# A change to a kernel

A Trainium2 kernel in raw Bass for eight cores. Each change is traced through the code before it is run; then its result is given, and at the end why.

## The inputs

From the reference program:

~~~python
kernel_name = 'mk_adj_resnorm_d2_adj_r2_c2de1d'
~~~

The reference program's inputs, by name, type and shape, before any split over the cores:

~~~text
x: float32 [128, 64, 512]
adj: float32 [64, 64]
L0_gnn_W_lang: float32 [512, 512]
L0_gnn_W_grav: float32 [512, 512]
L0_gnn_W_V: float32 [512, 512]
L0_gnn_W_O: float32 [512, 512]
L0_gnn_gate_logit: float32 []
L0_gnn_log_sigma: float32 []
L1_gnn_bias: float32 [512]
~~~

## The kernel

This version passes the check below. Parts that the changes do not touch are left out, as marked.

~~~python
from contextlib import ExitStack
import concourse.bass as bass
from concourse import mybir
CORES = 8
GRAPHS, NODES, DIM = 128, 64, 512
PART = 128
TOKENS = GRAPHS * NODES // CORES
BLOCK = 512
NB = TOKENS // BLOCK
TPB = BLOCK // PART
TILES = TOKENS // PART
DC = DIM // PART
SQUARE = 32
QUADRANTS = PART // SQUARE
WARM_UP = 8
SMALL_COLS = 2 * NODES + 2
EPS = 1e-8
LN_EPS = 1e-5
LANG, GRAV = 0, 1
Z_FILLS = 2 * DC
M_FILL = NB * Z_FILLS
Y_FILL = M_FILL + DC
OUT_ON_DVE = (7,)
OUT_ON_ACT = tuple(t for t in range(TILES) if t not in OUT_ON_DVE)
STORED_BY_ACT = (6,)
WHOLE_TILES = (6, 7)
LANG_STEPS = ("TURN_A TURN_B SUM_1 SUM_2 SUM_3 SUM_4 SUM_5 SUM_6 SUM_7 SUM WHOLE_A WHOLE DIAG SQ SQ_MAX POSITIVE TURNED "
              "ROWS COLS DEG DEG_MAX DEG_INV FACTOR SCALED").split()
GRAV_STEPS = ("TURN_A TURN_B SUM_1 SUM_2 SUM_3 SUM_4 SUM_5 SUM_6 SUM_7 SUM WHOLE_A WHOLE DIAG SQ TURNED ROWS DIST MASKED "
              "DEG DEG_MAX DEG_INV FACTOR SCALED").split()
K_STEPS = "K_SUM K_TURNED".split()
def build(nc, x, xT, w_langT, w_gravT, w_v, w_oT, small, bias, out):
    fp32, fp32r = mybir.dt.float32, mybir.dt.float32r
    ALU, ACT, AX = mybir.AluOpType, mybir.ActivationFunctionType, mybir.AxisListType
    x_blk = x.rearrange("(s t p) d -> s p t d", t=TPB, p=PART)
    out_tile = out.rearrange("(t p) d -> t p d", p=PART)
    with ExitStack() as ctx:
        def sb(name, shape, dt=fp32):
            return ctx.enter_context(nc.sbuf_tensor(name, shape, dt))
        def sem(name):
            return ctx.enter_context(nc.semaphore(name))
        stage = [sb(f"stage{n}", [PART, DC, DIM]) for n in range(4)]
        lang_raw, hT_raw0, grav_raw, hT_raw1 = stage
        v_raw, o_raw = lang_raw, hT_raw0
        x_in = [grav_raw, hT_raw1]
        o_blk = [v_raw, o_raw]
        def split_pair(name):
            return sb(f"{name}_hi", [PART, DC, DIM], fp32r), sb(f"{name}_lo", [PART, DC, DIM], fp32r)
        lang_hi, lang_lo = split_pair("lang")
        grav_hi, grav_lo = split_pair("grav")
        v_hi, v_lo = split_pair("v")
        o_hi, o_lo = split_pair("o")
        hT_split = [split_pair(f"hT{b}") for b in range(NB)]
        hT_hi, hT_lo = [p[0] for p in hT_split], [p[1] for p in hT_split]
# ... lines 55 to 63 left out
        S = [sb(f"S{w}", [PART, TPB, NODES]) for w in range(2)]
        D = [sb(f"D{w}", [PART, TPB, NODES]) for w in range(2)]
        scale_turned = [sb(f"scale_turned{w}", [PART, TPB, SQUARE]) for w in range(2)]
        scale_cols = [sb(f"scale_cols{w}", [PART, TPB, NODES]) for w in range(2)]
        K = sb("K", [PART, TPB, NODES])
        K_turned = sb("K_turned", [PART, TPB, NODES])
        KT = sb("KT", [PART, TPB, PART])
# ... lines 71 to 95 left out
        ring = [ctx.enter_context(nc.psum_tensor(f"ring{b}", [PART, BLOCK], fp32)) for b in range(4)]
        gram = [ctx.enter_context(nc.psum_tensor(f"gram{w}", [PART, TPB, 2, PART], fp32)) for w in range(2)]
        gram_bank = [gram[w][:, 2 * p:2 * p + 2, :, :].rearrange("p t l n -> p (t l n)")
                     for w in range(2) for p in range(2)]
        mix_bank = gram_bank + [ring[0][:, :], ring[1][:, :]] + gram_bank[:2]
        attend_bank = [ring[2][:, :], ring[3][:, :]]
        def fill_bank(n):
            if n in (DC, DC + 1):
                return gram_bank[2 + n - DC]
            if n >= Y_FILL:
                return ring[(n - Y_FILL) % 2][:, :]
            return ring[n % 4][:, :]
        def bank_before(n):
            earlier = [m for m in range(n) if m not in (DC, DC + 1) and m % 4 == n % 4]
            return earlier[-1]
        lang_loaded = [sem(f"lang_loaded{c}") for c in range(DC)]
        hT0_loaded = [sem(f"hT0_loaded{c}") for c in range(DC)]
        grav_loaded = [sem(f"grav_loaded{c}") for c in range(DC)]
        hT1_loaded = [sem(f"hT1_loaded{c}") for c in range(DC)]
        v_loaded = [sem(f"v_loaded{c}") for c in range(DC)]
        o_loaded = [sem(f"o_loaded{c}") for c in range(DC)]
        small_loaded = sem("small_loaded")
# ... lines 118 to 127 left out
        filled = sem("filled")
        taken_hi = sem("taken_hi")
        taken_lo = sem("taken_lo")
# ... lines 131 to 161 left out
        GRAV_HI = (2, 6, 7, 8)
        HT0_LO = (2, 5, 7, 9)
        GRAV_LO = (3, 10, 11, 12)
        NEG_C_DONE, SCALARS_DONE = 2, 4
        POOL_CONSTANTS, MASK_DONE, W1_DONE = 3, 6, 8
        def z_number(b, w, j):
            return b * Z_FILLS + w * DC + j
        def gram_number(b, w):
            return 2 * b + w
        def lang_at(b, name):
            return len(LANG_STEPS) * b + LANG_STEPS.index(name) + 1
        def grav_at(b, name):
            return len(GRAV_STEPS) * b + GRAV_STEPS.index(name) + 1
        def k_at(b, name):
            return len(K_STEPS) * b + K_STEPS.index(name) + 1
        def low_square(q, m):
            dst = KT[q * SQUARE:(q + 1) * SQUARE, :, m * SQUARE:(m + 1) * SQUARE]
            src = K_turned[m * SQUARE:(m + 1) * SQUARE, :, q % 2 * SQUARE:(q % 2 + 1) * SQUARE]
            return dst, src
        def scale_square(w, q, m):
            dst = scale_cols[w][q * SQUARE:(q + 1) * SQUARE, :, m % 2 * SQUARE:(m % 2 + 1) * SQUARE]
            return dst, scale_turned[w][m * SQUARE:(m + 1) * SQUARE, :, :]
        block = ctx.enter_context(nc.Block())
        @block.sync
        def _(sp):
            def load_first(c):
                sp.dma_start(lang_raw[:, c, :], w_langT[c * PART:(c + 1) * PART, :]).then_inc(lang_loaded[c], 16)
                sp.dma_start(hT_raw0[:, c, :], xT[0, c]).then_inc(hT0_loaded[c], 16)
            def load_grav(c):
                sp.dma_start(grav_raw[:, c, :], w_gravT[c * PART:(c + 1) * PART, :]).then_inc(grav_loaded[c], 16)
# ... lines 192 to 200 left out
            for c in range(DC):
                sp.dma_start(hT_raw1[:, c, :], xT[1, c]).then_inc(hT1_loaded[c], 16)
            sp.wait_ge(split_lo, LANG_HT0)
            for c in range(DC):
                sp.dma_start(v_raw[:, c, :], w_v[c * PART:(c + 1) * PART, :]).then_inc(v_loaded[c], 16)
                sp.dma_start(o_raw[:, c, :], w_oT[c * PART:(c + 1) * PART, :]).then_inc(o_loaded[c], 16)
            sp.wait_ge(split_lo, GRAV_SPLIT)
# ... lines 208 to 221 left out
        def _(pe):
            def three_pass(dst, terms, done):
                last = None
                for n, (a_hi, a_lo, b_hi, b_lo) in enumerate(terms):
                    pe.matmul(dst, a_hi, b_hi, start=n == 0, stop=False)
                    pe.matmul(dst, a_hi, b_lo, start=False, stop=False)
                    last = pe.matmul(dst, a_lo, b_hi, start=False, stop=n == len(terms) - 1)
                last.then_inc(done, 1)
            def z_fill(b, w, j):
                n = z_number(b, w, j)
                w_hi, w_lo = ((lang_hi, lang_lo), (grav_hi, grav_lo))[w]
                if n not in (DC, DC + 1):
                    pe.wait_ge(taken_lo, bank_before(n) + 1)
                sl = slice(j * PART, (j + 1) * PART)
                begun = n in (DC, DC + 1)
                for k in range(1 if begun else 0, DC):
                    if b == 0 and j == 0:
                        pe.wait_ge(split_lo, GRAV_LO[k])
                    if b == 1 and w == 0 and j == 0:
                        pe.wait_ge(split_lo_pool, k + 1)
                    pe.matmul(fill_bank(n), w_hi[:, k, sl], hT_hi[b][:, k, :], start=k == 0, stop=False)
                    pe.matmul(fill_bank(n), w_hi[:, k, sl], hT_lo[b][:, k, :], start=False, stop=False)
                    last = pe.matmul(fill_bank(n), w_lo[:, k, sl], hT_hi[b][:, k, :], start=False, stop=k == DC - 1)
                last.then_inc(filled, 1)
            def gram_fill(b, w):
                if b == 0 and w == GRAV:
                    pe.wait_ge(taken_lo, DC + 2)
                if b > 0 and w == LANG:
                    pe.wait_ge(lang_step, lang_at(b - 1, "WHOLE"))
                if b > 0 and w == GRAV:
                    pe.wait_ge(grav_step, grav_at(b - 1, "WHOLE"))
                for k in range(DC):
                    pe.wait_ge(taken_lo, z_number(b, w, k) + 1)
                    for t in range(TPB):
                        sl = slice(t * PART, (t + 1) * PART)
                        last = pe.matmul(gram[w][:, t, :, :], zT[:, k, w, 0, sl], zT[:, k, w, :, sl],
                                         start=k == 0 and t % 2 == 0, stop=k == DC - 1, skip_group_check=True)
                last.then_inc(gram_filled, 1)
            def m_fill(i):
                n = M_FILL + i
                pe.wait_ge(taken_lo, n - DC + 1)
                if i == 0:
                    pe.wait_ge(split_lo_pool, 3 * DC)
                sl = slice(i * PART, (i + 1) * PART)
                three_pass(fill_bank(n), [(v_hi[:, k, sl], v_lo[:, k, sl], o_hi[:, k, :], o_lo[:, k, :])
                                          for k in range(DC)], filled)
            def y_fill(t):
                n = Y_FILL + t
                if t >= 2:
                    pe.wait_ge(taken_lo, n - 1)
                b, sl = t // TPB, slice(t % TPB * PART, (t % TPB + 1) * PART)
                for c in range(DC):
                    if t == 0:
                        pe.wait_ge(taken_lo, M_FILL + max(c + 1, 2))
                    pe.matmul(fill_bank(n), hT_hi[b][:, c, sl], M_hi[:, c, :], start=c == 0, stop=False)
                    pe.matmul(fill_bank(n), hT_hi[b][:, c, sl], M_lo[:, c, :], start=False, stop=False)
                    last = pe.matmul(fill_bank(n), hT_lo[b][:, c, sl], M_hi[:, c, :], start=False, stop=c == DC - 1)
                last.then_inc(filled, 1)
            def attend(t):
# ... lines 281 to 289 left out
                pe.wait_ge(kt_lo_ready, b + 1)
                pe.wait_ge(taken_lo, Y_FILL + t + 1)
                pe.matmul(dst, KT_hi[b][:, c, :], y_hi[t], start=False, stop=False, skip_group_check=True)
                pe.matmul(dst, KT_hi[b][:, c, :], y_lo[t], start=False, stop=False, skip_group_check=True)
# ... lines 294 to 310 left out
            def first_z():
                for k in range(DC):
                    pe.wait_ge(lang_hi_ready, k + 1)
                    pe.wait_ge(split_hi, HT0_HI[k])
                    for j in range(DC):
                        sl = slice(j * PART, (j + 1) * PART)
                        pe.matmul(fill_bank(j), lang_hi[:, k, sl], hT_hi[0][:, k, :], start=k == 0, stop=False)
                    pe.wait_ge(split_lo, HT0_LO[k])
                    for j in range(DC):
                        sl = slice(j * PART, (j + 1) * PART)
                        pe.matmul(fill_bank(j), lang_hi[:, k, sl], hT_lo[0][:, k, :], start=False, stop=False)
                        last = pe.matmul(fill_bank(j), lang_lo[:, k, sl], hT_hi[0][:, k, :], start=False, stop=k == DC - 1)
                        if k == DC - 1:
                            last.then_inc(filled, 1)
                    if k == 0:
                        pe.wait_ge(split_lo, GRAV_LO[0])
                        for j in range(2):
                            bank, sl = fill_bank(z_number(0, GRAV, j)), slice(j * PART, (j + 1) * PART)
                            pe.matmul(bank, grav_hi[:, 0, sl], hT_hi[0][:, 0, :], start=True, stop=False)
                            pe.matmul(bank, grav_hi[:, 0, sl], hT_lo[0][:, 0, :], start=False, stop=False)
                            pe.matmul(bank, grav_lo[:, 0, sl], hT_hi[0][:, 0, :], start=False, stop=False)
            pe.wait_ge(pool_setup, 1)
            for n in range(WARM_UP):
                pe.matmul(ring[0][:, 0:PART], KT[:, 0, :], KT[:, 0, :], start=True, stop=True)
            first_z()
            z_fill(0, GRAV, 0)
            z_fill(0, GRAV, 1)
            gram_fill(0, LANG)
            z_fill(0, GRAV, 2)
            z_fill(0, GRAV, 3)
            z_fill(1, LANG, 0)
            gram_fill(0, GRAV)
            z_fill(1, LANG, 1)
            z_fill(1, LANG, 2)
            z_fill(1, LANG, 3)
            z_fill(1, GRAV, 0)
            gram_fill(1, LANG)
# ... lines 348 to 380 left out
        def _(act):
            def split(raw, hi, c, loaded):
                act.wait_ge(loaded, 16)
                act.activation(hi[:, c, :], raw[:, c, :], ACT.Copy).then_inc(split_hi, 1)
            def take(n, dst):
                act.wait_ge(filled, n + 1)
                act.activation(dst, fill_bank(n), ACT.Copy).then_inc(taken_hi, 1)
            def take_z(b, w, j):
                if b > 0 and j == 0:
                    act.wait_ge(gram_filled, gram_number(b - 1, w) + 1)
                take(z_number(b, w, j), zT[:, j, w, 0, :])
            def take_m(i):
                take(M_FILL + i, M_hi[:, i, :])
            def take_y(t):
                if t == 0:
                    act.wait_ge(gram_filled, 2 * NB)
                take(Y_FILL + t, o[t] if t in WHOLE_TILES else y_hi[t])
            def scale_squares(b, w):
                if w == LANG:
                    act.wait_ge(lang_step, lang_at(b, "TURNED"))
                else:
                    act.wait_ge(grav_step, grav_at(b, "TURNED"))
                for q in range(QUADRANTS):
                    dst, src = scale_square(w, q, q)
                    act.activation(dst, src, ACT.Copy).then_inc(scale_own[w], 1)
            def exponentials(b):
                if b == 0:
                    act.wait_ge(dve_setup, NEG_C_DONE)
                act.wait_ge(grav_step, grav_at(b, "DIST"))
                act.activation(S[GRAV][:, :, :], S[GRAV][:, :, :], ACT.Exp, scale=neg_c[:, 0:1]).then_inc(exp_ready, 1)
            def kt_squares(b):
                if b > 0:
                    act.wait_ge(kt_lo_ready, b)
                act.wait_ge(k_step, k_at(b, "K_TURNED"))
                for q in range(QUADRANTS):
                    dst, src = low_square(q, q)
                    act.activation(dst, src, ACT.Copy).then_inc(kt_diag, 1)
            def kt_high(b):
                act.wait_ge(kt_diag, QUADRANTS * (b + 1))
                act.wait_ge(kt_off, QUADRANTS * (b + 1))
                act.activation(KT_hi[b][:, :, :], KT[:, :, :], ACT.Copy).then_inc(kt_hi_ready, 1)
            def seed_x(t):
                if t % TPB == 0:
                    act.wait_ge(x_loaded[t // TPB], 16)
                if t < 2:
                    act.wait_ge(taken_lo, M_FILL + DC - 2 + t + 1)
                else:
                    act.wait_ge(h1_lo_ready, t - 1)
                act.activation(attend_bank[t % 2], x_tile[t], ACT.Copy).then_inc(x_seeded, 1)
            def seed_bias(t):
                if t == 0:
                    act.wait_ge(bias_loaded, 16)
                    act.wait_ge(lang_step, lang_at(1, "WHOLE"))
                elif t == 2:
                    act.wait_ge(grav_step, grav_at(1, "WHOLE"))
                elif t in (4, 5) and t + 2 not in WHOLE_TILES:
                    act.wait_ge(taken_lo, Y_FILL + t + 3)
                elif t in (4, 5):
                    act.wait_ge(taken_hi, Y_FILL + t + 3)
                elif t >= 6:
                    act.wait_ge(out_ready, OUT_ON_ACT.index(t - 6) + 1)
                act.activation(mix_bank[t], bias_b[:, :], ACT.Copy).then_inc(bias_seeded, 1)
            def h1_high(t):
                dst = o[t] if t in WHOLE_TILES else h1_hi[t]
                act.wait_ge(negated[0], t + 1)
                act.activation(dst, attend_bank[t % 2], ACT.Identity, bias=neg_m[0][:, t:t + 1])\
                    .then_inc(h1_hi_ready, 1)
            def w1_high(t):
                if t == 0:
                    act.wait_ge(pool_setup, W1_DONE)
                dst = W1_whole[:, WHOLE_TILES.index(t), :] if t in WHOLE_TILES else W1_hi[:, t, :]
                act.wait_ge(ln_step[0], t + 1)
                act.activation(dst, W1[:, :], ACT.Copy, scale=rstd[0][:, t:t + 1]).then_inc(w1_hi_ready, 1)
            def out_tile_norm(t):
                act.wait_ge(shifted, t + 1)
                act.activation(o[t], mix_bank[t], ACT.Identity, bias=shift[:, t:t + 1],
                               scale=rstd[1][:, t:t + 1]).then_inc(out_ready, 1)
            def store_tile(t):
                act.wait_ge(out_ready, OUT_ON_ACT.index(t) + 1)
                act.dma_start(out_tile[t], o[t]).then_inc(out_stored, 16)
            def gate_exponentials():
                act.wait_ge(small_loaded, 16)
                act.activation(wtmp[:, 0:1], gate_in, ACT.Exp, scale=-1.0).then_inc(exps_ready, 1)
                act.activation(wtmp[:, 1:2], sigma_in, ACT.Exp, scale=-2.0).then_inc(exps_ready, 1)
# ... lines 465 to 469 left out
            split(grav_raw, grav_hi, 1, grav_loaded[1])
            split(grav_raw, grav_hi, 2, grav_loaded[2])
            gate_exponentials()
            split(grav_raw, grav_hi, 3, grav_loaded[3])
            split(hT_raw1, hT_hi[1], 0, hT1_loaded[0])
            split(hT_raw1, hT_hi[1], 1, hT1_loaded[1])
            take_z(0, LANG, 0)
            take_z(0, LANG, 1)
            take_z(0, LANG, 2)
            take_z(0, LANG, 3)
            split(hT_raw1, hT_hi[1], 2, hT1_loaded[2])
            split(hT_raw1, hT_hi[1], 3, hT1_loaded[3])
            take_z(0, GRAV, 0)
            split(v_raw, v_hi, 0, v_loaded[0])
            split(o_raw, o_hi, 0, o_loaded[0])
            take_z(0, GRAV, 1)
            split(v_raw, v_hi, 1, v_loaded[1])
            split(o_raw, o_hi, 1, o_loaded[1])
            split(v_raw, v_hi, 2, v_loaded[2])
            split(o_raw, o_hi, 2, o_loaded[2])
            split(v_raw, v_hi, 3, v_loaded[3])
            take_z(0, GRAV, 2)
            split(o_raw, o_hi, 3, o_loaded[3])
            take_z(0, GRAV, 3)
            take_z(1, LANG, 0)
            scale_squares(0, LANG)
            take_z(1, LANG, 1)
            take_z(1, LANG, 2)
            take_z(1, LANG, 3)
            scale_squares(0, GRAV)
            exponentials(0)
            take_z(1, GRAV, 0)
            take_z(1, GRAV, 1)
            kt_squares(0)
            kt_high(0)
            take_z(1, GRAV, 2)
            take_z(1, GRAV, 3)
            take_m(0)
            seed_bias(0)
            seed_bias(1)
            take_m(1)
            take_m(2)
            seed_bias(2)
            seed_bias(3)
            seed_x(0)
            scale_squares(1, GRAV)
            take_m(3)
            scale_squares(1, LANG)
            take_y(0)
            seed_x(1)
            exponentials(1)
            take_y(1)
            h1_high(0)
            w1_high(0)
            take_y(2)
            seed_x(2)
            h1_high(1)
            take_y(3)
            w1_high(1)
            seed_x(3)
            kt_squares(1)
            kt_high(1)
            h1_high(2)
            take_y(4)
            w1_high(2)
            seed_x(4)
            h1_high(3)
            take_y(5)
            w1_high(3)
            seed_x(5)
            h1_high(4)
            w1_high(4)
            take_y(6)
            seed_x(6)
            seed_bias(4)
            out_tile_norm(0)
            h1_high(5)
            w1_high(5)
            out_tile_norm(1)
            seed_x(7)
            take_y(7)
            seed_bias(5)
            seed_bias(6)
# ... lines 553 to 564 left out
        def _(dve):
            def lang_high(c):
                dve.wait_ge(lang_loaded[c], 16)
                dve.tensor_copy(lang_hi[:, c, :], lang_raw[:, c, :]).then_inc(lang_hi_ready, 1)
            def lang_low(c):
                dve.wait_ge(lang_hi_ready, c + 1)
                dve.tensor_tensor(lang_lo[:, c, :], lang_raw[:, c, :], lang_hi[:, c, :].bitcast(fp32), ALU.subtract)\
                    .then_inc(split_lo, 1)
            def split(raw, hi, lo, c, n):
                dve.wait_ge(split_hi, n)
                dve.tensor_tensor(lo[:, c, :], raw[:, c, :], hi[:, c, :].bitcast(fp32), ALU.subtract)\
                    .then_inc(split_lo, 1)
            def take(n, hi, lo):
                dve.wait_ge(taken_hi, n + 1)
                dve.tensor_tensor(lo, fill_bank(n), hi.bitcast(fp32), ALU.subtract).then_inc(taken_lo, 1)
            def take_z(b, w, j):
                take(z_number(b, w, j), zT[:, j, w, 0, :], zT[:, j, w, 1, :])
            def take_m(i):
                take(M_FILL + i, M_hi[:, i, :], M_lo[:, i, :])
            def take_y(t):
                take(Y_FILL + t, y_hi[t], y_lo[t])
            def gate_and_width():
                dve.wait_ge(exps_ready, 2)
                dve.tensor_scalar(wtmp[:, 2:3], wtmp[:, 0:1], 1.0, None, ALU.add).then_inc(dve_setup, 1)
                dve.tensor_scalar(neg_c[:, :], wtmp[:, 1:2], -0.5, None, ALU.mult).then_inc(dve_setup, 1)
                dve.wait_ge(dve_setup, 1)
                dve.reciprocal(gain[:, 0:1], wtmp[:, 2:3]).then_inc(dve_setup, 1)
                dve.wait_ge(dve_setup, 3)
                dve.tensor_scalar(gain[:, 1:2], gain[:, 0:1], -1.0, 1.0, ALU.mult, ALU.add).then_inc(dve_setup, 1)
            eye_b = eye.unsqueeze(1).to_broadcast([PART, TPB, NODES])
            mask_t = mask[:, :].unsqueeze(1).to_broadcast([PART, TPB, NODES])
            def over_cols(v):
                return v[:, :].unsqueeze(2).to_broadcast([PART, TPB, NODES])
            step = [lang_step, grav_step]
            at = [lang_at, grav_at]
            def turn_gram(b, w):
                dve.wait_ge(gram_filled, gram_number(b, w) + 1)
                for g in range(2):
                    rows = slice(g * NODES, (g + 1) * NODES)
                    dve.transpose(turned[w][rows, :, :], gram[w][rows, :, 1, rows]).then_inc(step[w], 1)
            def sum_gram(b, w):
                dve.wait_ge(step[w], at[w](b, "TURN_B"))
                for q in range(QUADRANTS):
                    g, rows = q // 2, slice(q * SQUARE, (q + 1) * SQUARE)
                    for c in range(2):
                        mirror = slice((2 * g + c) * SQUARE, (2 * g + c + 1) * SQUARE)
                        cols, turned_cols = slice(c * SQUARE, (c + 1) * SQUARE), slice(
                            q % 2 * SQUARE, (q % 2 + 1) * SQUARE)
                        dve.tensor_tensor(S[w][rows, :, cols], gram[w][rows, :, 0, mirror],
                                          turned[w][mirror, :, turned_cols], ALU.add).then_inc(step[w], 1)
            def whole_gram(b, w):
                dve.wait_ge(step[w], at[w](b, "SUM"))
                for g in range(2):
                    rows = slice(g * NODES, (g + 1) * NODES)
                    dve.tensor_tensor(S[w][rows, :, :], gram[w][rows, :, 1, rows], S[w][rows, :, :], ALU.add)\
                        .then_inc(step[w], 1)
            def diagonal(b, w):
                if b == 0:
                    dve.wait_ge(small_loaded, 16)
                dve.wait_ge(step[w], at[w](b, "WHOLE"))
                dve.tensor_tensor(D[w][:, :, :], S[w][:, :, :], eye_b, ALU.mult).then_inc(step[w], 1)
            def squares(b, w):
                dve.wait_ge(step[w], at[w](b, "DIAG"))
                dve.reduce_sum(scale[w][:, :], D[w][:, :, :], AX.X).then_inc(step[w], 1)
            def turn_scale(b, w):
                dve.transpose(scale_turned[w][:, :, :], scale[w][:, :].unsqueeze(2).to_broadcast([PART, TPB, SQUARE]))\
                    .then_inc(step[w], 1)
            def column_factors(b, w):
                dve.wait_ge(step[w], at[w](b, "TURNED"))
                for q in range(QUADRANTS):
                    dst, src = scale_square(w, q, q ^ 1)
                    dve.tensor_copy(dst, src).then_inc(scale_off[w], 1)
            def columns_ready(b, w):
                dve.wait_ge(scale_off[w], QUADRANTS * (b + 1))
                dve.wait_ge(scale_own[w], QUADRANTS * (b + 1))
            def lang_squares_max(b):
                dve.wait_ge(lang_step, lang_at(b, "SQ"))
                dve.tensor_scalar(sq_max[:, :], scale[LANG][:, :], EPS * EPS, None, ALU.max).then_inc(lang_step, 1)
            def lang_positive(b):
                if b == 0:
                    dve.wait_ge(pool_setup, MASK_DONE)
                dve.wait_ge(lang_step, lang_at(b, "DIAG"))
                dve.scalar_tensor_tensor(S[LANG][:, :, :], S[LANG][:, :, :], 0.0, mask_t, ALU.max, ALU.mult)\
                    .then_inc(lang_step, 1)
            def lang_turn_norms(b):
                dve.wait_ge(rnorm_ready, b + 1)
                turn_scale(b, LANG)
            def lang_rows(b):
                dve.wait_ge(lang_step, lang_at(b, "POSITIVE"))
                dve.tensor_tensor(S[LANG][:, :, :], S[LANG][:, :, :], over_cols(scale[LANG]), ALU.mult)\
                    .then_inc(lang_step, 1)
            def lang_cols(b):
                columns_ready(b, LANG)
                dve.wait_ge(lang_step, lang_at(b, "ROWS"))
                dve.tensor_tensor(S[LANG][:, :, :], S[LANG][:, :, :], scale_cols[LANG][:, :, :], ALU.mult)\
                    .then_inc(lang_step, 1)
            def grav_turn_squares(b):
                dve.wait_ge(grav_step, grav_at(b, "SQ"))
                turn_scale(b, GRAV)
            def grav_rows(b):
                dve.scalar_tensor_tensor(S[GRAV][:, :, :], S[GRAV][:, :, :], -2.0, over_cols(scale[GRAV]),
                                         ALU.mult, ALU.add).then_inc(grav_step, 1)
            def grav_distance(b):
                columns_ready(b, GRAV)
                dve.wait_ge(grav_step, grav_at(b, "ROWS"))
                dve.tensor_tensor(S[GRAV][:, :, :], scale_cols[GRAV][:, :, :], S[GRAV][:, :, :], ALU.add)\
                    .then_inc(grav_step, 1)
            def grav_masked(b):
                dve.wait_ge(exp_ready, b + 1)
                dve.scalar_tensor_tensor(S[GRAV][:, :, :], S[GRAV][:, :, :], 1.0, mask_t, ALU.min, ALU.mult)\
                    .then_inc(grav_step, 1)
            def degrees(b, w):
                dve.wait_ge(step[w], at[w](b, ("COLS", "MASKED")[w]))
                dve.reduce_sum(deg[w][:, :], S[w][:, :, :], AX.X).then_inc(step[w], 1)
            def degrees_max(b, w):
                dve.wait_ge(step[w], at[w](b, "DEG"))
                dve.tensor_scalar(deg[w][:, :], deg[w][:, :], EPS, None, ALU.max).then_inc(step[w], 1)
            def degrees_inverse(b, w):
                dve.wait_ge(step[w], at[w](b, "DEG_MAX"))
                dve.reciprocal(deg[w][:, :], deg[w][:, :]).then_inc(step[w], 1)
            def row_factors(b, w):
                if b == 0:
                    dve.wait_ge(dve_setup, SCALARS_DONE)
                dve.wait_ge(step[w], at[w](b, "DEG_INV"))
                dve.tensor_scalar(deg[w][:, :], deg[w][:, :], gain[:, w:w + 1], None, ALU.mult).then_inc(step[w], 1)
            def scale_kernel(b, w):
                dve.wait_ge(step[w], at[w](b, "FACTOR"))
                dve.tensor_tensor(S[w][:, :, :], S[w][:, :, :], over_cols(deg[w]), ALU.mult).then_inc(step[w], 1)
            def sum_kernels(b):
                dve.wait_ge(lang_step, lang_at(b, "SCALED"))
                dve.wait_ge(grav_step, grav_at(b, "SCALED"))
                dve.tensor_tensor(K[:, :, :], S[LANG][:, :, :], S[GRAV][:, :, :], ALU.add).then_inc(k_step, 1)
            def turn_weights(b):
                dve.wait_ge(k_step, k_at(b, "K_SUM"))
                if b > 0:
                    dve.wait_ge(kt_diag, QUADRANTS * b)
                dve.transpose(K_turned[:, :, :], K[:, :, :]).then_inc(k_step, 1)
            def kt_squares(b):
                if b > 0:
                    dve.wait_ge(kt_hi_ready, b)
                dve.wait_ge(k_step, k_at(b, "K_TURNED"))
                for q in range(QUADRANTS):
                    dst, src = low_square(q, q ^ 1)
                    dve.tensor_copy(dst, src).then_inc(kt_off, 1)
            def kt_low(b):
                dve.wait_ge(kt_hi_ready, b + 1)
                dve.tensor_tensor(KT_lo[b][:, :, :], KT[:, :, :], KT_hi[b][:, :, :].bitcast(fp32), ALU.subtract)\
                    .then_inc(kt_lo_ready, 1)
            def residual_sums(t):
                dve.wait_ge(attend_filled, t + 1)
                dve.bn_stats(st[0][:, t, :], attend_bank[t % 2]).then_inc(sums[0], 1)
            def mix_sums(t):
                dve.wait_ge(mix_filled, t + 1)
                dve.bn_stats(st[1][:, t, :], mix_bank[t]).then_inc(sums[1], 1)
            def mean_variance(n, t):
                dve.wait_ge(sums[n], t + 1)
                dve.bn_aggr(mv[n][:, t, :], st[n][:, t, :]).then_inc(moments[n], 1)
            def negate_mean(n, t):
                dve.wait_ge(moments[n], t + 1)
                dve.tensor_scalar(neg_m[n][:, t:t + 1], mv[n][:, t, 0:1], -1.0, None, ALU.mult)\
                    .then_inc(negated[n], 1)
            def guard_variance(n, t):
                dve.wait_ge(moments[n], t + 1)
                dve.tensor_scalar(var_e[n][:, t:t + 1], mv[n][:, t, 1:2], LN_EPS, None, ALU.add)\
                    .then_inc(guarded[n], 1)
            def h1_low(t):
                dve.wait_ge(h1_hi_ready, t + 1)
                dve.scalar_tensor_tensor(h1_lo[t], attend_bank[t % 2], neg_m[0][:, t:t + 1], h1_hi[t].bitcast(fp32),
                                         ALU.add, ALU.subtract).then_inc(h1_lo_ready, 1)
            def w1_low(t):
                dve.wait_ge(w1_hi_ready, t + 1)
                dve.scalar_tensor_tensor(W1_lo[:, t, :], W1[:, :], rstd[0][:, t:t + 1], W1_hi[:, t, :].bitcast(fp32),
                                         ALU.mult, ALU.subtract).then_inc(w1_lo_ready, 1)
            def out_tile_norm(t):
                dve.wait_ge(ln_step[1], t + 1)
                dve.tensor_scalar(o[t], mix_bank[t], mv[1][:, t, 0:1], rstd[1][:, t:t + 1],
                                  ALU.subtract, ALU.mult).then_inc(out_ready_dve, 1)
# ... lines 742 to 758 left out
            take_z(0, LANG, 0)
            take_z(0, LANG, 1)
            take_z(0, LANG, 2)
            take_z(0, LANG, 3)
            take_z(0, GRAV, 0)
            take_z(0, GRAV, 1)
            turn_gram(0, LANG)
            sum_gram(0, LANG)
            take_z(0, GRAV, 2)
            whole_gram(0, LANG)
            diagonal(0, LANG)
            squares(0, LANG)
            take_z(0, GRAV, 3)
            lang_squares_max(0)
            lang_positive(0)
            take_z(1, LANG, 0)
            lang_turn_norms(0)
            column_factors(0, LANG)
            turn_gram(0, GRAV)
            sum_gram(0, GRAV)
            take_z(1, LANG, 1)
            whole_gram(0, GRAV)
            take_z(1, LANG, 2)
            diagonal(0, GRAV)
            squares(0, GRAV)
            grav_turn_squares(0)
            column_factors(0, GRAV)
            take_z(1, LANG, 3)
            grav_rows(0)
            grav_distance(0)
            lang_rows(0)
            lang_cols(0)
            grav_masked(0)
            take_z(1, GRAV, 0)
            degrees(0, LANG)
            degrees(0, GRAV)
            degrees_max(0, LANG)
            degrees_max(0, GRAV)
            degrees_inverse(0, LANG)
            degrees_inverse(0, GRAV)
            row_factors(0, LANG)
            row_factors(0, GRAV)
            scale_kernel(0, LANG)
            scale_kernel(0, GRAV)
            sum_kernels(0)
            turn_weights(0)
            kt_squares(0)
            take_z(1, GRAV, 1)
            turn_gram(1, LANG)
            kt_low(0)
            take_z(1, GRAV, 2)
            sum_gram(1, LANG)
            take_z(1, GRAV, 3)
            whole_gram(1, LANG)
            diagonal(1, LANG)
            take_m(0)
            squares(1, LANG)
            turn_gram(1, GRAV)
            sum_gram(1, GRAV)
            take_m(1)
            whole_gram(1, GRAV)
            diagonal(1, GRAV)
            lang_squares_max(1)
            squares(1, GRAV)
            take_m(2)
            grav_turn_squares(1)
            column_factors(1, GRAV)
            grav_rows(1)
            lang_positive(1)
            lang_turn_norms(1)
            grav_distance(1)
            take_m(3)
            column_factors(1, LANG)
            lang_rows(1)
            take_y(0)
            lang_cols(1)
            grav_masked(1)
            degrees(1, LANG)
            degrees(1, GRAV)
            degrees_max(1, LANG)
            degrees_max(1, GRAV)
            degrees_inverse(1, LANG)
            degrees_inverse(1, GRAV)
            row_factors(1, LANG)
            take_y(1)
            residual_sums(0)
            mean_variance(0, 0)
            negate_mean(0, 0)
            guard_variance(0, 0)
            row_factors(1, GRAV)
            scale_kernel(1, LANG)
            scale_kernel(1, GRAV)
            h1_low(0)
            take_y(2)
            w1_low(0)
            residual_sums(1)
            mean_variance(0, 1)
            negate_mean(0, 1)
            guard_variance(0, 1)
            sum_kernels(1)
            turn_weights(1)
            h1_low(1)
            take_y(3)
            w1_low(1)
            residual_sums(2)
            kt_squares(1)
            mean_variance(0, 2)
            negate_mean(0, 2)
            guard_variance(0, 2)
            mix_sums(0)
            kt_low(1)
            h1_low(2)
            take_y(4)
            w1_low(2)
            residual_sums(3)
            mean_variance(0, 3)
            negate_mean(0, 3)
            guard_variance(0, 3)
            mean_variance(1, 0)
            mix_sums(1)
            h1_low(3)
# ... lines 880 to 882 left out
            mean_variance(0, 4)
            negate_mean(0, 4)
            guard_variance(0, 4)
            guard_variance(1, 0)
            negate_mean(1, 0)
            mean_variance(1, 1)
            guard_variance(1, 1)
            mix_sums(2)
            h1_low(4)
            residual_sums(5)
            mean_variance(0, 5)
            negate_mean(0, 5)
            w1_low(4)
            guard_variance(0, 5)
            negate_mean(1, 1)
            mix_sums(3)
            mean_variance(1, 2)
            guard_variance(1, 2)
            h1_low(5)
            w1_low(5)
            mean_variance(1, 3)
            negate_mean(1, 2)
            guard_variance(1, 3)
# ... lines 906 to 910 left out
            mix_sums(4)
            residual_sums(7)
            mean_variance(0, 7)
            guard_variance(0, 7)
            negate_mean(0, 7)
            mix_sums(5)
            mean_variance(1, 4)
            mix_sums(6)
            guard_variance(1, 4)
            mean_variance(1, 5)
            negate_mean(1, 4)
            guard_variance(1, 5)
            mean_variance(1, 6)
            negate_mean(1, 5)
            guard_variance(1, 6)
            negate_mean(1, 6)
            mix_sums(7)
# ... lines 928 to 931 left out
        def _(pool):
            def split(raw, hi, lo, c, n):
                pool.wait_ge(split_hi, n + 1)
                pool.tensor_tensor(lo[:, c, :], raw[:, c, :], hi[:, c, :].bitcast(fp32), ALU.subtract)\
                    .then_inc(split_lo_pool, 1)
            def masks_and_mix_weights():
                pool.wait_ge(pool_setup, POOL_CONSTANTS)
                pool.wait_ge(small_loaded, 16)
                pool.tensor_tensor(mask[:, :], adj_in, eye, ALU.mult).then_inc(pool_setup, 1)
                pool.tensor_tensor(adj2[:, :], adj_in, adj_in, ALU.mult).then_inc(pool_setup, 1)
                pool.wait_ge(pool_setup, POOL_CONSTANTS + 2)
                pool.tensor_tensor(mask[:, :], adj_in, mask[:, :], ALU.subtract).then_inc(pool_setup, 1)
                for g in range(2):
                    rows = slice(g * NODES, (g + 1) * NODES)
                    pool.wait_ge(pool_setup, POOL_CONSTANTS + 3 + g)
                    pool.tensor_tensor(W1[rows, rows], adj2[rows, :], eye[rows, :], ALU.add).then_inc(pool_setup, 1)
                pool.wait_ge(pool_setup, W1_DONE)
            def inverse_norms(b):
                pool.wait_ge(lang_step, lang_at(b, "SQ_MAX"))
                pool.tensor_tensor(scale[LANG][:, :], sq_max[:, :], minus_half[:, :], ALU.pow).then_inc(rnorm_ready, 1)
            def inverse_deviation(n, t):
                sl = slice(t, t + 1)
                pool.wait_ge(guarded[n], t + 1)
                pool.tensor_tensor(rstd[n][:, sl], var_e[n][:, sl], minus_half[:, 0:1], ALU.pow)\
                    .then_inc(ln_step[n], 1)
            def out_shift(t):
                sl = slice(t, t + 1)
                pool.wait_ge(negated[1], t + 1)
                pool.wait_ge(ln_step[1], t + 1)
                pool.tensor_tensor(shift[:, sl], neg_m[1][:, sl], rstd[1][:, sl], ALU.mult).then_inc(shifted, 1)
# ... lines 962 to 981 left out
            inverse_deviation(0, 2)
            inverse_deviation(0, 3)
            inverse_deviation(0, 4)
            inverse_deviation(1, 0)
            out_shift(0)
            inverse_deviation(1, 1)
            inverse_deviation(0, 5)
            out_shift(1)
            inverse_deviation(1, 2)
            out_shift(2)
            inverse_deviation(1, 3)
            out_shift(3)
            inverse_deviation(0, 6)
            inverse_deviation(0, 7)
            inverse_deviation(1, 4)
            inverse_deviation(1, 5)
            out_shift(4)
            inverse_deviation(1, 6)
            out_shift(5)
            out_shift(6)
            inverse_deviation(1, 7)
def kernel(x, adj, L0_gnn_W_lang, L0_gnn_W_grav, L0_gnn_W_V, L0_gnn_W_O, L0_gnn_gate_logit,
           L0_gnn_log_sigma, L1_gnn_bias):
# ... lines 1005 to 1012 left out
    shared = {
# ... lines 1014 to 1017 left out
        "small": np.concatenate([np.tile(np.eye(NODES, dtype=np.float32), (two, 1)), np.tile(np.asarray(adj), (two, 1)),
# ... lines 1019 to 1023 left out
    aps = {n: nc.dram_tensor(n, a.shape, mybir.dt.from_np(a.dtype), kind="ExternalInput").ap()
           for n, a in arrays[0].items()}
    aps["out"] = nc.dram_tensor("out", (TOKENS, DIM), mybir.dt.float32, kind="ExternalOutput").ap()
# ... lines 1027 to 1030 left out
~~~

## The check

Each version is built for the chip and then run in the instruction-level simulator with its race detector on. The run must end, and the outputs must be finite and agree with the reference within bounds. A version can fail by a data race, a semaphore race, a deadlock, NaN or inf, wrong values, a read of memory that it has not written, or a refusal by the build. The simulator fills memory that was never written with NaN and refuses most reads of bytes that still belong to an earlier tile. The race detector takes semaphore waits and drains, with what follows from them, as order. Queue order serves between TensorE's matmuls and transposes, except in the row-tile case below; on another engine it does not order a compute instruction's write after an earlier compute instruction's read, whatever the distance. It also counts as data races, when nothing orders them, two engines on one PSUM bank and 32-partition quadrant, reads included; two matmuls from different row tiles of one tiling mode into one bank and quadrant; and two Pool instructions in which different Q7 cores both read or both write the same 16 partitions, the cores being counted from each operand's start partition. A wait on an engine's compute instruction covers its earlier compute instructions. Most reads of SBUF or PSUM bytes last written under another tensor's name are refused, padding included.

## Change 1, to the kernel above

~~~diff
--- before.py
+++ after.py
@@ -100,13 +100,13 @@
         mix_bank = gram_bank + [ring[0][:, :], ring[1][:, :]] + gram_bank[:2]
         attend_bank = [ring[2][:, :], ring[3][:, :]]
         def fill_bank(n):
-            if n in (DC, DC + 1):
-                return gram_bank[2 + n - DC]
+            if DC <= n < Z_FILLS:
+                return gram_bank[n - DC]
             if n >= Y_FILL:
                 return ring[(n - Y_FILL) % 2][:, :]
             return ring[n % 4][:, :]
         def bank_before(n):
-            earlier = [m for m in range(n) if m not in (DC, DC + 1) and m % 4 == n % 4]
+            earlier = [m for m in range(n) if not DC <= m < Z_FILLS and m % 4 == n % 4]
             return earlier[-1]
         lang_loaded = [sem(f"lang_loaded{c}") for c in range(DC)]
         hT0_loaded = [sem(f"hT0_loaded{c}") for c in range(DC)]
@@ -230,10 +230,10 @@
             def z_fill(b, w, j):
                 n = z_number(b, w, j)
                 w_hi, w_lo = ((lang_hi, lang_lo), (grav_hi, grav_lo))[w]
-                if n not in (DC, DC + 1):
+                if b > 0:
                     pe.wait_ge(taken_lo, bank_before(n) + 1)
                 sl = slice(j * PART, (j + 1) * PART)
-                begun = n in (DC, DC + 1)
+                begun = b == 0
                 for k in range(1 if begun else 0, DC):
                     if b == 0 and j == 0:
                         pe.wait_ge(split_lo, GRAV_LO[k])
@@ -244,8 +244,8 @@
                     last = pe.matmul(fill_bank(n), w_lo[:, k, sl], hT_hi[b][:, k, :], start=False, stop=k == DC - 1)
                 last.then_inc(filled, 1)
             def gram_fill(b, w):
-                if b == 0 and w == GRAV:
-                    pe.wait_ge(taken_lo, DC + 2)
+                if b == 0:
+                    pe.wait_ge(taken_lo, DC + 2 * (w + 1))
                 if b > 0 and w == LANG:
                     pe.wait_ge(lang_step, lang_at(b - 1, "WHOLE"))
                 if b > 0 and w == GRAV:
@@ -324,7 +324,7 @@
                             last.then_inc(filled, 1)
                     if k == 0:
                         pe.wait_ge(split_lo, GRAV_LO[0])
-                        for j in range(2):
+                        for j in range(DC):
                             bank, sl = fill_bank(z_number(0, GRAV, j)), slice(j * PART, (j + 1) * PART)
                             pe.matmul(bank, grav_hi[:, 0, sl], hT_hi[0][:, 0, :], start=True, stop=False)
                             pe.matmul(bank, grav_hi[:, 0, sl], hT_lo[0][:, 0, :], start=False, stop=False)
@@ -335,8 +335,8 @@
             first_z()
             z_fill(0, GRAV, 0)
             z_fill(0, GRAV, 1)
+            z_fill(0, GRAV, 2)
             gram_fill(0, LANG)
-            z_fill(0, GRAV, 2)
             z_fill(0, GRAV, 3)
             z_fill(1, LANG, 0)
             gram_fill(0, GRAV)
@@ -473,36 +473,36 @@
             split(grav_raw, grav_hi, 3, grav_loaded[3])
             split(hT_raw1, hT_hi[1], 0, hT1_loaded[0])
             split(hT_raw1, hT_hi[1], 1, hT1_loaded[1])
+            split(hT_raw1, hT_hi[1], 2, hT1_loaded[2])
+            split(hT_raw1, hT_hi[1], 3, hT1_loaded[3])
             take_z(0, LANG, 0)
             take_z(0, LANG, 1)
             take_z(0, LANG, 2)
             take_z(0, LANG, 3)
-            split(hT_raw1, hT_hi[1], 2, hT1_loaded[2])
-            split(hT_raw1, hT_hi[1], 3, hT1_loaded[3])
+            split(v_raw, v_hi, 0, v_loaded[0])
             take_z(0, GRAV, 0)
-            split(v_raw, v_hi, 0, v_loaded[0])
             split(o_raw, o_hi, 0, o_loaded[0])
+            split(v_raw, v_hi, 1, v_loaded[1])
             take_z(0, GRAV, 1)
-            split(v_raw, v_hi, 1, v_loaded[1])
             split(o_raw, o_hi, 1, o_loaded[1])
             split(v_raw, v_hi, 2, v_loaded[2])
             split(o_raw, o_hi, 2, o_loaded[2])
+            take_z(0, GRAV, 2)
             split(v_raw, v_hi, 3, v_loaded[3])
-            take_z(0, GRAV, 2)
             split(o_raw, o_hi, 3, o_loaded[3])
             take_z(0, GRAV, 3)
             take_z(1, LANG, 0)
-            scale_squares(0, LANG)
             take_z(1, LANG, 1)
             take_z(1, LANG, 2)
+            scale_squares(0, GRAV)
             take_z(1, LANG, 3)
-            scale_squares(0, GRAV)
+            scale_squares(0, LANG)
+            take_z(1, GRAV, 0)
             exponentials(0)
-            take_z(1, GRAV, 0)
             take_z(1, GRAV, 1)
             kt_squares(0)
+            take_z(1, GRAV, 2)
             kt_high(0)
-            take_z(1, GRAV, 2)
             take_z(1, GRAV, 3)
             take_m(0)
             seed_bias(0)
@@ -514,9 +514,9 @@
             seed_x(0)
             scale_squares(1, GRAV)
             take_m(3)
+            seed_x(1)
+            take_y(0)
             scale_squares(1, LANG)
-            take_y(0)
-            seed_x(1)
             exponentials(1)
             take_y(1)
             h1_high(0)
@@ -528,8 +528,8 @@
             w1_high(1)
             seed_x(3)
             kt_squares(1)
+            h1_high(2)
             kt_high(1)
-            h1_high(2)
             take_y(4)
             w1_high(2)
             seed_x(4)
@@ -538,10 +538,10 @@
             w1_high(3)
             seed_x(5)
             h1_high(4)
+            take_y(6)
             w1_high(4)
-            take_y(6)
+            seed_bias(4)
             seed_x(6)
-            seed_bias(4)
             out_tile_norm(0)
             h1_high(5)
             w1_high(5)
@@ -762,34 +762,34 @@
             take_z(0, LANG, 3)
             take_z(0, GRAV, 0)
             take_z(0, GRAV, 1)
+            take_z(0, GRAV, 2)
             turn_gram(0, LANG)
             sum_gram(0, LANG)
-            take_z(0, GRAV, 2)
+            take_z(0, GRAV, 3)
             whole_gram(0, LANG)
+            take_z(1, LANG, 0)
             diagonal(0, LANG)
-            squares(0, LANG)
-            take_z(0, GRAV, 3)
-            lang_squares_max(0)
-            lang_positive(0)
-            take_z(1, LANG, 0)
-            lang_turn_norms(0)
-            column_factors(0, LANG)
             turn_gram(0, GRAV)
             sum_gram(0, GRAV)
             take_z(1, LANG, 1)
             whole_gram(0, GRAV)
+            squares(0, LANG)
+            diagonal(0, GRAV)
             take_z(1, LANG, 2)
-            diagonal(0, GRAV)
             squares(0, GRAV)
+            lang_squares_max(0)
             grav_turn_squares(0)
             column_factors(0, GRAV)
+            grav_rows(0)
+            lang_positive(0)
             take_z(1, LANG, 3)
-            grav_rows(0)
+            lang_turn_norms(0)
             grav_distance(0)
+            column_factors(0, LANG)
             lang_rows(0)
             lang_cols(0)
+            take_z(1, GRAV, 0)
             grav_masked(0)
-            take_z(1, GRAV, 0)
             degrees(0, LANG)
             degrees(0, GRAV)
             degrees_max(0, LANG)
@@ -802,52 +802,51 @@
             scale_kernel(0, GRAV)
             sum_kernels(0)
             turn_weights(0)
+            take_z(1, GRAV, 1)
             kt_squares(0)
-            take_z(1, GRAV, 1)
             turn_gram(1, LANG)
+            take_z(1, GRAV, 2)
             kt_low(0)
-            take_z(1, GRAV, 2)
             sum_gram(1, LANG)
             take_z(1, GRAV, 3)
             whole_gram(1, LANG)
+            take_m(0)
             diagonal(1, LANG)
-            take_m(0)
-            squares(1, LANG)
             turn_gram(1, GRAV)
             sum_gram(1, GRAV)
             take_m(1)
             whole_gram(1, GRAV)
+            squares(1, LANG)
             diagonal(1, GRAV)
+            take_m(2)
+            squares(1, GRAV)
             lang_squares_max(1)
-            squares(1, GRAV)
-            take_m(2)
             grav_turn_squares(1)
             column_factors(1, GRAV)
             grav_rows(1)
             lang_positive(1)
+            take_m(3)
             lang_turn_norms(1)
             grav_distance(1)
-            take_m(3)
             column_factors(1, LANG)
+            take_y(0)
             lang_rows(1)
-            take_y(0)
             lang_cols(1)
             grav_masked(1)
             degrees(1, LANG)
             degrees(1, GRAV)
+            take_y(1)
+            residual_sums(0)
+            mean_variance(0, 0)
+            negate_mean(0, 0)
+            guard_variance(0, 0)
             degrees_max(1, LANG)
             degrees_max(1, GRAV)
             degrees_inverse(1, LANG)
             degrees_inverse(1, GRAV)
             row_factors(1, LANG)
-            take_y(1)
-            residual_sums(0)
-            mean_variance(0, 0)
-            negate_mean(0, 0)
-            guard_variance(0, 0)
             row_factors(1, GRAV)
             scale_kernel(1, LANG)
-            scale_kernel(1, GRAV)
             h1_low(0)
             take_y(2)
             w1_low(0)
@@ -855,22 +854,23 @@
             mean_variance(0, 1)
             negate_mean(0, 1)
             guard_variance(0, 1)
+            scale_kernel(1, GRAV)
             sum_kernels(1)
-            turn_weights(1)
             h1_low(1)
             take_y(3)
             w1_low(1)
             residual_sums(2)
+            turn_weights(1)
+            mean_variance(0, 2)
             kt_squares(1)
-            mean_variance(0, 2)
             negate_mean(0, 2)
             guard_variance(0, 2)
             mix_sums(0)
-            kt_low(1)
+            residual_sums(3)
             h1_low(2)
             take_y(4)
+            kt_low(1)
             w1_low(2)
-            residual_sums(3)
             mean_variance(0, 3)
             negate_mean(0, 3)
             guard_variance(0, 3)
@@ -887,6 +887,7 @@
             negate_mean(1, 0)
             mean_variance(1, 1)
             guard_variance(1, 1)
+            negate_mean(1, 1)
             mix_sums(2)
             h1_low(4)
             residual_sums(5)
@@ -894,7 +895,6 @@
             negate_mean(0, 5)
             w1_low(4)
             guard_variance(0, 5)
-            negate_mean(1, 1)
             mix_sums(3)
             mean_variance(1, 2)
             guard_variance(1, 2)
@@ -915,8 +915,8 @@
             negate_mean(0, 7)
             mix_sums(5)
             mean_variance(1, 4)
+            guard_variance(1, 4)
             mix_sums(6)
-            guard_variance(1, 4)
             mean_variance(1, 5)
             negate_mean(1, 4)
             guard_variance(1, 5)
@@ -985,8 +985,8 @@
             inverse_deviation(1, 0)
             out_shift(0)
             inverse_deviation(1, 1)
+            out_shift(1)
             inverse_deviation(0, 5)
-            out_shift(1)
             inverse_deviation(1, 2)
             out_shift(2)
             inverse_deviation(1, 3)
@@ -994,8 +994,8 @@
             inverse_deviation(0, 6)
             inverse_deviation(0, 7)
             inverse_deviation(1, 4)
+            out_shift(4)
             inverse_deviation(1, 5)
-            out_shift(4)
             inverse_deviation(1, 6)
             out_shift(5)
             out_shift(6)
~~~

### Trace

1. Hunks in order.
 - `fill_bank`/`bank_before`: fills 4..7 go to `gram_bank[0..3]` instead of 4, 5 to `gram_bank[2..3]` and 6, 7 to ring 2, 3.
 - `z_fill`: the bank wait is kept for b > 0 only; all four block 0 GRAV fills count as begun.
 - `gram_fill`: for b = 0 both kinds wait on `taken_lo`.
 - `first_z`: four early GRAV openings instead of two.
 - PE list: GRAV fill 2 goes before `gram_fill(0, LANG)`.
 - ACT list: splits, takes, `scale_squares`, `kt_high`, seeds and `take_y(6)` move.
 - DVE list: takes, graph steps, K steps, `residual_sums(3)`, `negate_mean(1,1)` and `guard_variance(1,4)` move.
 - Pool list: `out_shift(1)` and `out_shift(4)` move earlier.

2. Shapes. `gram[w]` is [128, 4, 2, 128] fp32, 4 KiB per partition, two banks; each `gram_bank` entry covers two t, 512 fp32, exactly one bank. Fills 4, 5 sit on `gram[0]`, and 6, 7 on `gram[1]`. The four openings read `grav_hi[:, 0, sl]` and `grav_lo[:, 0, sl]` for j = 0..3. The wait `GRAV_LO[0]` = 3 covers the whole chunk, since one subtract writes `lo[:, c, :]`. Operands are legal and written.

3. Does anything use the gram banks before the openings? The warm-up writes only `ring[0]`, and `first_z` LANG fills use ring 0..3. Each opening has start=True in its own bank; the PSUM page of the Trainium skill says such a matmul clears bits only in that bank, so the four open groups do not erase each other. `z_fill` continues at k = 1 with start=False. No bank wait is needed, as no earlier reader exists.

4. When may `gram_fill` overwrite? LANG: DC + 2*(0+1) = 6, so takes 0..5 are complete, including fills 4, 5 on `gram[0]`. GRAV: DC + 4 = 8, so fills 6, 7 are out. `taken_lo` is raised by DVE in number order (0..5, 6, 7, 8 in the new list), and each low take waits on `taken_hi`, so ACT's reads are covered too. At k = 0, t = 0 and t = 2 start, clearing old bits; t = 1 and t = 3 then overwrite. Stale z data cannot be added.

5. Ring reuse. n = 8 gives `bank_before` 0, wait 1; n = 9: 2; n = 10: earlier residue 2 is {2}, wait 3; n = 11: 4; n = 12: 8, wait 9; n = 15: 11, wait 12. `m_fill(0)`, n = 16, waits 13, meaning fill 12 was taken. Every ring bank is out before its next writer.

6. Is there a cycle in block 0? PE fills 4, 5, 6, then needs `taken_lo` 6. ACT takes 4 and 5 after `split(v_raw, v_hi, 0)`, whose load waits for `split_lo`. Those counts come from DVE subtracts ahead of its takes: the printed list after that point has none. DVE takes 6, turns LANG gram (`gram_filled` 1), takes 7 after PE's fill 7, takes 8, then turns GRAV gram (`gram_filled` 2, PE needing `taken_lo` 8). All are reachable. The order among `split_hi` increments stays hT1 0..3, v0, o0, v1, o1, v2, o2, v3, o3, so Pool's counts keep their meaning.

7. Step counters. Each named step must still come in list order. LANG block 0: turn, sum, whole, DIAG, SQ, SQ_MAX, POSITIVE, TURNED, ROWS, COLS. GRAV: DIAG, SQ, TURNED, ROWS, DIST, MASKED. Block 1 runs alike, then DEG, DEG_MAX, DEG_INV, FACTOR, SCALED. `grav_rows` has no wait of its own; `grav_turn_squares` before it waits SQ, which covers DIAG's read of S. `lang_positive` waits DIAG.

8. ACT and DVE in the first graph phase: ACT runs takes 8, 9, 10, `scale_squares(0, GRAV)`, take 11, `scale_squares(0, LANG)`, take 12, `exponentials(0)`. DVE gives GRAV TURNED before take 11, LANG TURNED before `lang_cols`, DIST before take 12, and `grav_masked` after it. No circle. `lang_turn_norms(0)` needs Pool's `inverse_norms(0)`; SQ_MAX now follows DVE take 10, which needs the hT1 splits from Pool. The Pool list there is left out, so its place relative to those splits cannot be checked.

9. K buffers. DVE `kt_squares(0)` precedes `kt_low(0)`; ACT `kt_high(0)` waits `kt_off` 4, now with take 14 ahead of it, which needs only PE. `turn_weights(1)` writes `K_turned`: `kt_diag` 4 covers ACT, and `kt_low(0)`'s wait on `kt_hi_ready` covers DVE's copies, as `kt_high` itself waited `kt_off`. `kt_squares(1)` writes KT after `kt_low(0)` read it; its wait on `k_step` K_TURNED(1) covers that read. ACT's side waits `kt_lo_ready` 1.

10. Block 1: `seed_x(1)` waits `taken_lo` M_FILL + 4, so M fill 3 has left ring[3]. DVE's `take_m(3)` comes after `grav_turn_squares(1)`, which is what ACT's preceding `scale_squares(1, GRAV)` needs. `take_y(0)` on ACT then precedes `scale_squares(1, LANG)`, and DVE's `take_y(0)` precedes `lang_cols(1)`. These meet.

11. Can `residual_sums(3)` before `h1_low(2)` block? `seed_x(3)` waits `h1_lo_ready` 2, from `h1_low(1)`, earlier; attend 3 needs `taken_lo` Y_FILL + 4, from `take_y(3)`, earlier, and `kt_lo_ready` 1. It reads ring[3] while `h1_high(2)` reads ring[2]. The PE order of attend and mix is left out; nothing printed makes attend 3 need tile 2's split. ACT's `h1_high(2)` before `kt_high(1)` needs `negate_mean(0, 2)`, which DVE issues without needing `kt_high(1)`.

12. Tail: `take_y(6)` before `w1_high(4)`: only mix 4 uses that weight, and its bias seed already waits `taken_hi` Y_FILL + 7, so fill Y 6 must be ahead of it. `seed_bias(4)` keeps that wait. `negate_mean(1, 1)` waits moments 2, already issued. Pool `out_shift(1)` waits `negated[1]` 2, which DVE reaches without `inverse_deviation(0, 5)`. `out_shift(4)` waits `negate_mean(1, 4)`, behind `mix_sums(6)`; that mix needs `inverse_deviation(0, 6)`, ahead on Pool. All clear.

13. Weighing: no printed line leads to a fault. The riskiest new access is `gram_fill(0, LANG)` overwriting banks that held GRAV fills 4 and 5; `pe.wait_ge(taken_lo, DC + 2 * (w + 1))` closes it. The remaining doubt is a deadlock through the omitted PE or Pool order. The forecast is a pass.

Verdict before the run: it passes the check (chance of passing: 88 in 100).

### Result

The version passed the check.

## Why change 1 passed

A near version failed with a data race:

~~~text
PsumBankConflict: PSUM bank conflict (core 0): PE WRITE(gram1) and the earlier Activation READ(gram1) both use PSUM bank 6, partitions 0-31, and nothing orders them: the earlier instruction is Activation instruction #27 and engine PE is only synchronized with Activation instructions through #23.
Prior Instruction I-715 : ACT Activation wait:S[filled]>=7 out=[dt.float32r@zT_set+5120:[[8192, 128], [1, 512]]] in=[dt.float32@gram1_set:[[1024, 128], [1, 512]], 0, 1, 0] func=ActivationFunctionType.Copy  update:S[taken_hi]++1
[cut]
~~~

From that version to this one:

~~~diff
--- before.py
+++ after.py
@@ -245,6 +245,6 @@
                 last.then_inc(filled, 1)
             def gram_fill(b, w):
-                if b == 0 and w == LANG:
-                    pe.wait_ge(taken_lo, DC + 2)
+                if b == 0:
+                    pe.wait_ge(taken_lo, DC + 2 * (w + 1))
                 if b > 0 and w == LANG:
                     pe.wait_ge(lang_step, lang_at(b - 1, "WHOLE"))
~~~

Moving block 0's GRAV fills 4 to 7 onto `gram_bank[0..3]` was the change most likely to break: 4 and 5 fill `gram[0]`, 6 and 7 fill `gram[1]`, and each Gram product later overwrites those banks.

`pe.wait_ge(taken_lo, DC + 2 * (w + 1))` gives 6 for LANG and 8 for GRAV. Every DVE take waits on `taken_hi`, so the count also covers ACT's reads.

The near version waited only when `b == 0 and w == LANG`. Its GRAV product then had just the loop's wait, `z_number(b, w, k) + 1`, which is 5 at k = 0, already met by the 6 of the LANG product. At k = 0 it writes both banks of `gram1`.

The message names ACT's read with `wait:S[filled]>=7`, which is the take of fill 6, as #27. PE was ordered only through #23. In the printed list, take 5 is followed by three splits and then take 6, which matches 23 to 27.

The rule is the check's: two engines on one PSUM bank and quadrant need a wait between them. The PSUM page agrees that the chip does not arbitrate this. In the earlier kernel fills 4 and 5 lay on `gram[1]`, and `DC + 2` protected them before the GRAV product.

The trace in hindsight. The forecast was right. Step 4 decided it: it derived 6 and 8 and tied `taken_lo` to both engines' reads. Step 13 named the LANG half as riskiest; the near run failed on the GRAV half, closed by the same line.

Two false steps. Step 9 says take 14 "needs only PE". Fill 14 also waits `taken_lo` 11, raised by DVE's take 10, which stands earlier in its list, so no cycle follows. Step 12 says "only mix 4 uses that weight", but DVE's `w1_low(4)` also waits on `w1_hi_ready` and reads it, so moving `w1_high(4)` behind `take_y(6)` can hold DVE too. Fill Y 6's own wait is `taken_lo` 25, raised by DVE's earlier `take_y(4)`, so nothing printed closes a cycle there either.

Steps 6, 8, 11 and 12 rested partly on left-out lines: `LANG_HT0`, the early Pool list, and the PE order of attend and mix. The pass settles those deadlock doubts for the simulator.

To carry over. When fills are moved into PSUM banks that a later product overwrites, count for each such product which fills lie in its banks, and check that its first start=True matmul waits until the last of them has been read out by both engines.
